# Start-up loads, the DVE statistics-and-mixing chain, w0 loading, last-image column products and basis-turn banks reordered for overlap

A Trainium2 kernel in raw Bass, reviewed for correctness before it was run.

## The reference

~~~python
import numpy as np
import jax
import jax.numpy as jnp
def _softmax(x, axis=-1):
    return jax.nn.softmax(x, axis=axis)
def _gelu(x):
    return jax.nn.gelu(x, approximate=True)
def _silu(x):
    return jax.nn.silu(x)
def _sigmoid(x):
    return jax.nn.sigmoid(x)
def _layernorm(x, axis=-1, eps=1e-5):
    m = jnp.mean(x, axis=axis, keepdims=True)
    v = jnp.var(x, axis=axis, keepdims=True)
    return (x - m) / jnp.sqrt(v + eps)
def _scatter_add(tgt, idx, src, axis=0):
    return tgt.at[idx].add(src)
def _segment_sum(src, seg, n):
    return jax.ops.segment_sum(src, seg, n)
kernel_name = 'mk_conv_preact_d2_conv_nhwc64_e7ce08'
def setup_inputs(seed: int = 0):
    np.random.seed(seed)
    _w = jnp.asarray
    def _rec_inputs():
        import jax
        import jax.numpy as jnp
        _gk = jax.random.key(seed)
        x = -0.000125 + 0.9999 * jax.random.normal(jax.random.fold_in(_gk, 1), (8, 256, 256, 64), jnp.float32)
        return x
    x = _rec_inputs()
    def _L0_conv_setup():
        import jax, jax.numpy as jnp
        import numpy as np
        MODES = 12
        IN_C = 64
        OUT_C = 64
        key = jax.random.key(seed)
        k1, k2, k3 = jax.random.split(key, 3)
        x = jax.random.normal(k1, (8, 256, 256, IN_C), dtype=jnp.float32)
        w_real = jax.random.normal(k2, (IN_C, OUT_C, MODES, MODES), dtype=jnp.float32) * 0.01
        w_imag = jax.random.normal(k3, (IN_C, OUT_C, MODES, MODES), dtype=jnp.float32) * 0.01
        return {'x': x, 'w_real': w_real, 'w_imag': w_imag}
    _L0_conv_all = _L0_conv_setup()
    _L0_conv_in = {k: v for k, v in _L0_conv_all.items() if k in ('w_real', 'w_imag', )}
    del _L0_conv_all
    def _L1_conv_setup():
        import jax, jax.numpy as jnp
        import numpy as np
        M0F, M0B, M1 = (16, 16, 17)
        key = jax.random.key(seed)
        k1, k2, k3 = jax.random.split(key, 3)
        X = jax.random.normal(k1, (16, 128, 128, 64), dtype=jnp.float32)
        kernel_re = jax.random.uniform(k2, (32, 17, 64, 64), dtype=jnp.float32)
        kernel_im = jax.random.uniform(k3, (32, 17, 64, 64), dtype=jnp.float32)
        return {'X': X, 'kernel_re': kernel_re, 'kernel_im': kernel_im}
    _L1_conv_all = _L1_conv_setup()
    _L1_conv_in = {k: v for k, v in _L1_conv_all.items() if k in ('kernel_re', 'kernel_im', )}
    del _L1_conv_all
    return {
        "x": x,
        "L0_conv_w_real": _L0_conv_in["w_real"],
        "L0_conv_w_imag": _L0_conv_in["w_imag"],
        "L1_conv_kernel_re": _L1_conv_in["kernel_re"],
        "L1_conv_kernel_im": _L1_conv_in["kernel_im"],
    }
def reference(x, L0_conv_w_real, L0_conv_w_imag, L1_conv_kernel_re, L1_conv_kernel_im):
    import jax
    import jax.numpy as jnp
    def _L0_conv_ref(x, w_real, w_imag):
        import jax, jax.numpy as jnp
        import numpy as np
        MODES = 12
        IN_C = 64
        OUT_C = 64
        xc = jnp.transpose(x, (0, 3, 1, 2)).astype(jnp.complex64)
        x_ft = jnp.fft.fft2(xc, axes=(-2, -1))
        x_ft = x_ft[:, :, :MODES, :MODES]
        w = w_real + 1j * w_imag
        out_ft = jnp.einsum('bcmn,comn->bomn', x_ft, w)
        B = x.shape[0]
        H, W = (x.shape[1], x.shape[2])
        out_full = jnp.zeros((B, OUT_C, H, W), dtype=jnp.complex64)
        out_full = out_full.at[:, :, :MODES, :MODES].set(out_ft)
        out = jnp.fft.ifft2(out_full, axes=(-2, -1))
        return jnp.transpose(jnp.real(out), (0, 2, 3, 1))
    def _L1_conv_ref(X, kernel_re, kernel_im):
        import jax, jax.numpy as jnp
        import numpy as np
        M0F, M0B, M1 = (16, 16, 17)
        kernel = kernel_re + 1j * kernel_im
        Co = kernel.shape[-2]
        s1, s2 = (X.shape[-3], X.shape[-2])
        Xf = jnp.fft.rfftn(X, axes=(-3, -2), norm='forward')
        Yf = jnp.zeros(Xf.shape[:-1] + (Co,), dtype=Xf.dtype)
        Yf = Yf.at[:, :M0F, :M1].set(jnp.einsum('xyij,bxyj->bxyi', kernel[:M0F, :M1], Xf[:, :M0F, :M1]))
        Yf = Yf.at[:, -M0B:, :M1].set(jnp.einsum('xyij,bxyj->bxyi', kernel[-M0B:, :M1], Xf[:, -M0B:, :M1]))
        return jnp.fft.irfftn(Yf, axes=(-3, -2), s=(s1, s2), norm='forward')
    def _gn(v, G=32, eps=1e-5):
        B_, H_, W_, C_ = v.shape
        g = v.reshape(B_, H_, W_, G, C_ // G)
        m = jnp.mean(g, axis=(1, 2, 4), keepdims=True)
        s = jnp.var(g, axis=(1, 2, 4), keepdims=True)
        return ((g - m) / jnp.sqrt(s + eps)).reshape(v.shape)
    def _ln_c(v, eps=1e-6):
        m = jnp.mean(v, axis=-1, keepdims=True)
        s = jnp.var(v, axis=-1, keepdims=True)
        return (v - m) / jnp.sqrt(s + eps)
    def _ln_t(v, eps=1e-5):
        m = jnp.mean(v, axis=-1, keepdims=True)
        s = jnp.var(v, axis=-1, keepdims=True)
        return (v - m) / jnp.sqrt(s + eps)
    def _to_tokens(v):
        B_, H_, W_, C_ = v.shape
        return v.reshape(B_, H_ * W_, C_)
    def _from_tokens(t, like):
        return t.reshape(like.shape)
    x = x + _L0_conv_ref(_gn(x), L0_conv_w_real, L0_conv_w_imag)
    x = x + _L1_conv_ref(_gn(x), L1_conv_kernel_re, L1_conv_kernel_im)
    return x
_drawn_inputs = setup_inputs
def setup_inputs(seed=0):
    import zlib
    import numpy as np
    out = dict(_drawn_inputs(seed))
    spreads = {}
    factors = {'L0_conv_w_real': 4.281, 'L0_conv_w_imag': 4.268}
    for name, (base, spread) in spreads.items():
        noise = np.random.default_rng([zlib.crc32(name.encode()), seed]).standard_normal(out[name].shape)
        drawn = base * np.exp(spread * noise) if base else spread * noise
        out[name] = jnp.asarray(drawn.astype(out[name].dtype))
    for name, factor in factors.items():
        out[name] = (out[name] * factor).astype(out[name].dtype)
    return out
~~~

## The kernel before

This version passed the check below.

Parts that the change does not touch are left out, as marked.

~~~python
from contextlib import ExitStack
import numpy as np
import concourse.bass as bass
from concourse import mybir
F32 = mybir.dt.float32
F32R = mybir.dt.float32r
ALU = mybir.AluOpType
ACT = mybir.ActivationFunctionType
AX = mybir.AxisListType
B, H, W, C = 8, 256, 256, 64
P = 128
HT = H // P
WF, WH = 2, W // 2
M0 = 12
MR, NR = 17, 17
MX = 2 * (MR - 1)
MODES = MX * NR
NPIX = H * W
G = C // 2
EPS = 1e-5
SLOTS = 8
WS = WH // SLOTS
SLOT = HT * WF * WS * C
WT = 8
TILES = WH // WT
HB = 2 * MR
NE, NO = NR // 2 + 1, NR // 2
CG = 4
GROUPS = C // CG
BANK = 512
CHUNK = 16
CHUNKS = MODES // CHUNK
KG = CHUNK // 4
WIDE = 4
QG = 8
QGROUPS = -(-HB // QG)
PIECES = SLOTS // 2
PW = 2 * WS
ZG = BANK // (WF * PW)
ZGROUPS = C // ZG
FT = SLOTS * HT * WF * 2
PT = FT // PIECES
ZBANKS = (2, 3, 0, 1)
LOW = 64
def columns(names_widths):
    at, out = 0, {}
    for name, width in names_widths:
        out[name] = (at, width)
        at += width
    return out, at
EARLY, EARLY_W = columns([("rows", HT * WF * 2 * HB), ("even", 2 * NE), ("odd", 2 * NO), ("turn", P), ("flip", P),
                          ("flipturn", P), ("minus_j", P), ("place_re", P), ("place_im", P), ("place_conj", P),
                          ("pair", P), ("pair_top", P), ("spread", P), ("ones", 1), ("eps", 1), ("minus_n_top", 1),
                          ("two_top", 1)])
STEPS = ["group_sums", "mean0", "meansq_x", "mean0_sq", "var0", "inv0", "dc0", "staged0", "staged0_dc", "y0_a", "y0_b",
         "seed_n0", "seed", "yh", "yh_dc", "cross", "cross_yh", "add_modes", "add_conj", "quad", "dquad", "mean1",
         "var1_part", "mean1_sq", "var1", "inv1", "inv1n", "dc1"]
AFTER = {name: i + 1 for i, name in enumerate(STEPS)}
LATE, LATE_W = columns([("ident", P)])
BACK, BACK_W = columns([("rows_high", HT * P), ("rows_low", HT * P), ("cols_high", W), ("cols_low", W)])
def rounded(a):
    bits = np.asarray(a, np.float32).view(np.uint32).astype(np.uint64)
    return ((bits + 0x7FF + ((bits >> 12) & 1)) & 0xFFFFF000).astype(np.uint32).view(np.float32).astype(np.float64)
def constants():
    early, late = np.zeros((P, EARLY_W)), np.zeros((P, LATE_W))
    def put(t, where, name, value, row=0):
        a, w = where[name]
# ... lines 68 to 91 left out
    put(early, EARLY, "spread", np.tile(np.kron(np.eye(G), np.ones((1, 2))), (1, 2)) / (2 * NPIX))
# ... lines 93 to 107 left out
def spectral_layers(nc, x, w_re, w_im, k_re, k_im, early_c, late_c, back_c, out):
    ctx = ExitStack()
    with ctx:
        def sem(name):
            return ctx.enter_context(nc.semaphore(name))
        place = [1152]
        def sb(name, width, dtype=F32, at=None):
            here = place[0] if at is None else at
            if at is None:
# ... lines 117 to 129 left out
        banks = ctx.enter_context(nc.psum_tensor("banks", [P, 8, BANK], F32))
        def const(name, rows=P):
            t, where = (early, EARLY) if name in EARLY else (late, LATE)
            a, w = where[name]
            return t[0:rows, a:a + w]
        def split(name, a=0, w=None):
            at, width = BACK[name]
            return back[:, at + a:at + a + (w or width)]
        xs = ring[:, :].rearrange("p (s ht wf w c) -> p s ht wf w c", s=SLOTS, ht=HT, wf=WF, w=WS)
        xpos = ring[:, :].rearrange("p (hf pos g two) -> p hf g pos two", hf=2, g=G, two=2)
        xmv = xm[:, :].rearrange("p (m n b) -> p m n b", n=NR, b=B)
        def part(a, w, rows=P):
            return arena[0:rows, a:a + w], a + w
        rows_f, at = part(0, C * WH, 2 * HB)
# ... lines 144 to 184 left out
        tb = early[0:C, 0:HB * 2 * NR].rearrange("o (m r q n) -> o m r q n", m=MR, r=2, q=2)
        tbf = early[0:C, 0:HB * 2 * NR].rearrange("o (k nb) -> o k nb", k=HB)
        qsv = qs[:, :].rearrange("nb (o k) -> nb o k", k=HB)
        zv = z[:, :].rearrange("p (j wf w o) -> p j wf w o", j=2, wf=WF, w=PW)
        zg_view = z[:, :].rearrange("p (j x o) -> p j o x", j=2, o=C)
        def vec(i, rows=P):
            return small[0:rows, i * B:(i + 1) * B]
        gsum, mean0, mean0_sq, var0, std0, inv0, dc0, quad, dquad = (vec(i) for i in range(9))
        mean1, mean1_sq, var1, std1, inv1, inv1n, meansq_x = (vec(i) for i in range(9, 16))
        consts_loaded, back_loaded = sem("consts_loaded"), sem("back_loaded")
        pads_cleared = sem("pads_cleared")
        x_loaded = [sem(f"x_loaded{s}") for s in range(SLOTS)]
        rows_done, rows_stored = sem("rows_done"), sem("rows_stored")
        turned, turn_stored = sem("turned"), sem("turn_stored")
        cols_done, cols_stored = sem("cols_done"), sem("cols_stored")
        modes_done, modes_stored = sem("modes_done"), sem("modes_stored")
        stats_done, stat_step, sumsq_done = sem("stats_done"), sem("stat_step"), sem("sumsq_done")
        w0_loaded = sem("w0_loaded")
        pe_mix, act_mix, dve_mix = sem("pe_mix"), sem("act_mix"), sem("dve_mix")
        y0_done, y0_stored = sem("y0_done"), sem("y0_stored")
# ... lines 205 to 213 left out
        field_done, added = sem("field_done"), sem("added")
        stored = [sem(f"stored{s}") for s in range(SLOTS)]
        x_dram = x.rearrange("b (ht p) (wf s w) c -> b s ht p wf (w c)", p=P, wf=WF, s=SLOTS)
        out_dram = out.rearrange("b (ht p) (wf s w) c -> b s ht p wf (w c)", p=P, wf=WF, s=SLOTS)
        k_dram = [k.rearrange("x y i j -> (x y i j)").rearrange("(k g p ej) -> k p g ej", g=KG, p=P, ej=2 * C)
                  for k in (k_re, k_im)]
        block = ctx.enter_context(nc.Block())
        @block.sync
        def _(sp):
            sp.dma_start(early[:, :], early_c).then_inc(consts_loaded, 16)
            sp.dma_start(late[:, :], late_c).then_inc(consts_loaded, 16)
            sp.dma_start(back_raw, back_c).then_inc(back_loaded, 16)
            def load_x(b, s):
                for ht in range(HT):
                    src = x_dram[bass.ds(b, 1), s, ht].rearrange("b p wf n -> p (b wf) n")
                    sp.dma_start(xs[:, s, ht].rearrange("p wf w c -> p wf (w c)"), src).then_inc(x_loaded[s], 16)
            for s in range(SLOTS):
                load_x(0, s)
            with sp.Fori(1, B) as b:
                for s in range(SLOTS):
                    sp.wait_ge(rows_done, (b - 1) * TILES + 2 * s + 2)
                    if s % 4 == 0:
                        sp.wait_ge(stats_done, (b - 1) * TILES + 2 * s + 2)
                    load_x(b, s)
            sp.wait_ge(cols_done, B)
            sp.wait_ge(turned, B * GROUPS)
            sp.dma_start(w0v[0:C], w_re.rearrange("c o m n -> c o (m n)")).then_inc(w0_loaded, 16)
            sp.dma_start(w0v[C:P], w_im.rearrange("c o m n -> c o (m n)")).then_inc(w0_loaded, 16)
            def load_k(k, i):
                for ri in range(2):
                    src = k_dram[ri][k] if isinstance(k, int) else \
                        k_dram[ri][bass.ds(k, 1)].rearrange("k p g ej -> p (k g) ej")
                    sp.dma_start(rawv[:, i, :, ri].rearrange("p g e j -> p g (e j)"), src).then_inc(k_loaded[i], 16)
            sp.wait_ge(y0_done, 5)
            load_k(0, 0)
            load_k(1, 1)
            with sp.Fori(1, CHUNKS // 2) as kk:
                for i in range(2):
                    sp.wait_ge(regrouped_act, (kk - 1) * 2 + i + 1)
                    sp.wait_ge(regrouped_dve, (kk - 1) * 2 + i + 1)
                    load_k(2 * kk + i, i)
            def write_out(b, s, k):
                for ht in range(HT):
                    sp.wait_ge(added, k * FT + (s * HT + ht + 1) * (FT // SLOTS // HT))
                    dst = out_dram[bass.ds(b, 1), s, ht].rearrange("b p wf n -> p (b wf) n")
                    sp.dma_start(dst, xs[:, s, ht].rearrange("p wf w c -> p wf (w c)")).then_inc(stored[s], 16)
            def image(k, b, again):
                for s in range(SLOTS):
                    write_out(b, s, k)
                    if again and s >= 2:
                        sp.wait_ge(stored[s - 2], k * 32 + 32)
                        load_x(k, s - 2)
                if again:
                    for s in (SLOTS - 2, SLOTS - 1):
                        sp.wait_ge(stored[s], k * 32 + 32)
                        load_x(k, s)
            image(0, B - 1, True)
# ... lines 271 to 273 left out
            for s in range(SLOTS):
                sp.wait_ge(stored[s], B * 32)
        @block.tensor
        def _(pe):
            row_basis = const("rows").rearrange("p (ht wf k) -> p ht wf k", ht=HT, wf=WF)
            def row_product(b, t, i):
                ht, wf = i // WF, i % WF
                if i == 0:
                    pe.wait_ge(x_loaded[t // 2], b * 32 + 32)
                    if not (isinstance(b, int) and b == 0 and t < 4):
                        pe.wait_ge(rows_stored, b * TILES + t - 3)
                last = nc.tensor.matmul(banks[0:2 * HB, t % 4], row_basis[:, ht, wf],
                                        xs[:, t // 2, ht, wf, (t % 2) * WT:(t % 2 + 1) * WT, :],
                                        start=(i == 0), stop=(i == HT * WF - 1))
                if i == HT * WF - 1:
                    last.then_inc(rows_done, 1)
            def turn_group(b, g, first):
                if g == 0:
                    pe.wait_ge(rows_stored, b * TILES + TILES)
                if not first:
                    pe.wait_ge(turn_stored, b * GROUPS + g - 1)
                    if g < 2:
                        pe.wait_ge(modes_stored, b * 2)
                elif g >= 2:
                    pe.wait_ge(turn_stored, g - 1)
                for j in range(CG):
                    last = nc.tensor.transpose(banks[:, 4 + g % 2, j * 2 * HB:(j + 1) * 2 * HB],
                                               rows_f[:, g * CG + j, :], const("ident")[0:2 * HB, 0:2 * HB])
                last.then_inc(turned, 1)
            def column_mode(b, i, first):
                if i == 0:
                    pe.wait_ge(turn_stored, b * GROUPS + GROUPS)
                    if not first:
                        pe.wait_ge(cols_stored, b * 2)
                odd, m = i // MR, i % MR
                name, width = (("even", 2 * NE), ("odd", 2 * NO))[odd]
                last = nc.tensor.matmul(banks[:, 6 + odd, m * width:(m + 1) * width],
                                        rows_t[:, i * 2 * C:(i + 1) * 2 * C], const(name), start=True, stop=True)
                if i == 2 * MR - 1:
                    last.then_inc(cols_done, 1)
            def complex_modes(b):
                pe.wait_ge(cols_stored, b * 2 + 2)
                for minus, mats in ((0, ("ident", "turn")), (1, ("flip", "flipturn"))):
                    for q in range(2):
                        src = cols_fv[:, q, 16:0:-1, :] if minus else cols_fv[:, q, 0:16, :]
                        last = nc.tensor.matmul(banks[:, 4 + minus, 0:MODES // 2], const(mats[q]), src,
                                                start=(q == 0), stop=(q == 1))
                    last.then_inc(modes_done, 1)
            pe.wait_ge(consts_loaded, 32)
            for t in range(TILES):
                for i in range(4):
                    row_product(0, t, i)
            def forward(b, first):
                for t in range(4):
                    for i in range(4):
                        row_product(b, t, i)
                        turn_group(b - 1, t * 4 + i, first)
                ahead = 2 * MR - 7 * 4
                for i in range(ahead):
                    column_mode(b - 1, i, first)
                for t in range(4, TILES):
                    for i in range(4):
                        row_product(b, t, i)
                        if t < 11:
                            column_mode(b - 1, ahead + (t - 4) * 4 + i, first)
                    if t == 12:
                        complex_modes(b - 1)
            forward(1, True)
            with pe.Fori(2, B) as b:
                forward(b, False)
            for g in range(GROUPS):
                turn_group(B - 1, g, False)
            for i in range(2 * MR):
                column_mode(B - 1, i, False)
            complex_modes(B - 1)
            pe.wait_ge(sumsq_done, B)
            pe.wait_ge(cols_stored, 2 * B)
            for b in range(B):
                last = nc.tensor.matmul(banks[0:G, 6, b:b + 1], sumsqv[:, b, :], const("ones"), start=True, stop=True)
            last.then_inc(pe_mix, 1)
            pe.wait_ge(modes_stored, 2 * B)
            nc.tensor.matmul(banks[:, 7, 0:B], const("pair_top"), xm[:, 0:B], start=True, stop=True)
            pe.wait_ge(dve_mix, AFTER["group_sums"])
            nc.tensor.matmul(banks[:, 7, B:2 * B], const("spread", G), gsum[0:G], start=True, stop=True
                             ).then_inc(pe_mix, 1)
            pe.wait_ge(dve_mix, AFTER["staged0_dc"])
            for t in range(3):
                nc.tensor.matmul(banks[:, t, 0:48 * B], const("minus_j"), xs0f[:, t * 48:(t + 1) * 48, 0, :],
                                 start=True, stop=True).then_inc(pe_mix, 1)
            pe.wait_ge(w0_loaded, 32)
            for t in range(5):
                f0, f1 = t * 32, min(t * 32 + 32, L0)
                pe.wait_ge(act_mix, 2 + (f1 - 1) // 48)
                for f in reversed(range(f0, f1)):
                    a = max(f0, f - WIDE + 1)
                    last = nc.tensor.matmul(banks[0:C, 3 + t, (a - f0) * 2 * B:(f + 1 - f0) * 2 * B], w0v[:, :, f],
                                            xs0f[:, a:f + 1], start=True, stop=True)
                last.then_inc(y0_done, 1)
            pe.wait_ge(y0_stored, 3)
            pe.wait_ge(dve_mix, AFTER["y0_b"])
            for t in range(3):
                for v, name in enumerate(("place_re", "place_im")):
                    nc.tensor.matmul(banks[:, t, 0:48 * B], const(name, C), y0f[:, t * 48:(t + 1) * 48, v, :],
                                     start=(v == 0), stop=(v == 1))
            for v, name in enumerate(("place_re", "place_conj")):
                last = nc.tensor.matmul(banks[:, 3, 0:(M0 - 1) * B], const(name, C),
                                        y0v[:, M0 - 1:0:-1, 0, v * B:(v + 1) * B], start=(v == 0), stop=(v == 1))
            last.then_inc(pe_mix, 1)
            pe.wait_ge(dve_mix, AFTER["dquad"])
            nc.tensor.matmul(banks[:, 4, 0:B], const("pair_top"), xm[:, 0:B], start=True, stop=True)
            nc.tensor.matmul(banks[:, 4, B:2 * B], const("pair"), dquad, start=True, stop=True).then_inc(pe_mix, 1)
            def prepare(k, i, reused):
                pe.wait_ge(regrouped_act, k + 1)
# ... lines 387 to 390 left out
                for e in range(2):
                    for g in range(KG):
                        last = nc.tensor.transpose(banks[:, 2 * i + e, g * P:(g + 1) * P], raw2v[:, i, g, e, :],
                                                   const("ident"))
                    last.then_inc(kt_done, 1)
                pe.wait_ge(staged, k + 1)
                if reused:
# ... lines 398 to 400 left out
            def mix(k, i, reused):
# ... lines 402 to 406 left out
                for f in reversed(range(CHUNK)):
                    a = max(0, f - WIDE + 1)
                    last = nc.tensor.matmul(banks[0:C, 6 + i, a * 2 * B:(f + 1) * 2 * B], ktv[:, i, f],
                                            xstv[:, i, a:f + 1], start=True, stop=True)
                last.then_inc(mixed, 1)
            prepare(0, 0, False)
            prepare(1, 1, False)
# ... lines 414 to 421 left out
            prepare(CHUNKS - 1, 1, True)
            mix(CHUNKS - 2, 0, True)
            mix(CHUNKS - 1, 1, True)
            def turn_basis(k, j, first=False):
                if j == 0:
                    pe.wait_ge(tb_ready, k + 1)
                if j >= 2:
                    pe.wait_ge(q_low, k * QGROUPS + j - 1)
                a = j * QG * 2 * NR
                last = nc.tensor.matmul(banks[:, j % 2, 0:C], early[0:C, a:a + P], const("ident")[0:C, 0:C],
                                        start=True, stop=True)
                for c in range(1, min(QG, HB - j * QG)):
                    last = nc.tensor.transpose(banks[0:2 * NR, j % 2, c * C:(c + 1) * C], tbf[:, j * QG + c, :],
                                               const("ident")[0:C, 0:C])
                last.then_inc(q_done, 1)
            def columns_group(k, n, first=False):
                j, zg = n // ZGROUPS, n % ZGROUPS
                if n == 0:
                    pe.wait_ge(q_low, k * QGROUPS + QGROUPS)
                if first and n == 0:
                    pe.wait_ge(pads_cleared, 1)
                    pe.wait_ge(split_ready, 1)
                if not (first and n < 4):
                    pe.wait_ge(z_low, k * PIECES * ZGROUPS + n - 3)
                for c in range(ZG):
                    for part in ("high", "low"):
                        where = split("cols_" + part).rearrange("nb (wf w) -> nb wf w", wf=WF)
                        last = nc.tensor.matmul(banks[0:HB, ZBANKS[n % 4], c * WF * PW:(c + 1) * WF * PW],
                                                qsv[:, zg * ZG + c, :], where[:, :, j * PW:(j + 1) * PW],
                                                start=(part == "high"), stop=(part == "low"))
                last.then_inc(z_done, 1)
            def rows_tile(k, t, first=False):
                j, s, ht, wf, wh = t // PT, t // 8, t // 4 % 2, t // 2 % 2, t % 2
                if t % PT == 0:
# ... lines 456 to 461 left out
                for part in ("high", "low"):
                    last = nc.tensor.matmul(banks[:, 4 + t % 4, :], split("rows_" + part, ht * P, P),
                                            zv[:, j % 2, wf, w_at:w_at + WT, :],
                                            start=(part == "high"), stop=(part == "low"))
                last.then_inc(field_done, 1)
            def inverse(k, first, more):
                for t in range(FT):
                    j, i = t // PT, t % PT
# ... lines 470 to 487 left out
        def _(act):
            def store_rows(b, t, reused):
                act.wait_ge(rows_done, b * TILES + t + 1)
                if reused and t == 0:
                    act.wait_ge(turned, b * GROUPS)
                nc.scalar.copy(rows_f[:, :, t * WT:(t + 1) * WT].rearrange("k c w -> k w c"),
                               banks[0:2 * HB, t % 4, :].rearrange("k (w c) -> k w c", c=C)).then_inc(rows_stored, 1)
            def store_turned(b, g, reused):
                act.wait_ge(turned, b * GROUPS + g + 1)
                if reused and g == 0:
                    act.wait_ge(cols_done, b)
                nc.scalar.copy(rows_tv[:, :, g * CG:(g + 1) * CG].rearrange("w k c -> w c k"),
                               banks[:, 4 + g % 2, 0:CG * 2 * HB].rearrange("w (c k) -> w c k", c=CG)
                               ).then_inc(turn_stored, 1)
            def store_columns(b, reused):
                act.wait_ge(cols_done, b + 1)
                if reused:
                    act.wait_ge(modes_done, 2 * b)
                for odd, n in ((0, NE), (1, NO)):
                    nc.scalar.copy(cols_fv[:, :, :, odd::2].rearrange("p q m n -> p m q n"),
                                   banks[:, 6 + odd, 0:MR * 2 * n].rearrange("p (m q n) -> p m q n", m=MR, q=2)
                                   ).then_inc(cols_stored, 1)
            def store_modes(b):
                act.wait_ge(modes_done, 2 * b + 2)
                for minus in range(2):
                    dst = xm[:, :].rearrange("p (f b) -> p f b", b=B)[:, minus * MODES // 2:(minus + 1) * MODES // 2,
                                                                     bass.ds(b, 1)]
                    nc.scalar.copy(dst, banks[:, 4 + minus, 0:MODES // 2].rearrange("p (f b) -> p f b", b=1)
                                   ).then_inc(modes_stored, 1)
            act.wait_ge(back_loaded, 16)
            nc.scalar.copy(back[:, :], back_raw).then_inc(split_ready, 1)
            for t in range(TILES):
                store_rows(0, t, False)
            def forward(b, first):
                for g in range(GROUPS):
                    store_turned(b - 1, g, not first)
                for t in range(11):
                    store_rows(b, t, True)
                store_columns(b - 1, not first)
                for t in range(11, 13):
                    store_rows(b, t, True)
# ... lines 529 to 537 left out
            store_modes(B - 1)
            act.wait_ge(dve_mix, AFTER["var0"])
            nc.scalar.activation(std0, var0, ACT.Sqrt, bias=const("eps")).then_inc(act_mix, 1)
            for t in range(3):
                act.wait_ge(pe_mix, 3 + t)
                nc.scalar.copy(xs0f[:, t * 48:(t + 1) * 48, 1, :],
                               banks[:, t, 0:48 * B].rearrange("p (f b) -> p f b", b=B)).then_inc(act_mix, 1)
            for t, n in ((0, 32), (2, 32), (4, 16)):
                act.wait_ge(y0_done, t + 1)
                nc.scalar.copy(y0[:, t * BANK:t * BANK + n * 2 * B], banks[0:C, 3 + t, 0:n * 2 * B]
                               ).then_inc(y0_stored, 1)
            act.wait_ge(dve_mix, AFTER["var1"])
            nc.scalar.activation(std1, var1, ACT.Sqrt, bias=const("eps")).then_inc(act_mix, 1)
            def regroup(k, i, loads, reused):
                act.wait_ge(k_loaded[i], loads * 32)
                if reused:
                    act.wait_ge(kt_done, 2 * k - 2)
                nc.scalar.copy(raw2v[:, i, :, :, 0:C], rawv[:, i, :, 0]).then_inc(regrouped_act, 1)
            def prepare(k, i, reused):
                act.wait_ge(kt_done, 2 * k + 1)
                if reused:
                    act.wait_ge(mixed, k - 1)
                nc.scalar.copy(ktv[:, i, :, 0::2], banks[:, 2 * i, :].rearrange("p (f i) -> p f i", f=CHUNK)
                               ).then_inc(kt_act, 1)
                act.wait_ge(turned_done, k + 1)
                nc.scalar.copy(xstv[:, i, :, 1, :], banks[:, 4 + i, 0:CHUNK * B].rearrange("p (f b) -> p f b", b=B)
                               ).then_inc(turned_stored, 1)
            act.wait_ge(pe_mix, 6)
            act.wait_ge(dve_mix, AFTER["dquad"])
            regroup(0, 0, 1, False)
            regroup(1, 1, 1, False)
            prepare(0, 0, False)
            regroup(2, 0, 2, True)
            prepare(1, 1, False)
            with act.Fori(1, CHUNKS // 2 - 1) as kk:
                regroup(2 * kk + 1, 1, kk + 1, True)
                prepare(2 * kk, 0, True)
# ... lines 575 to 577 left out
            prepare(CHUNKS - 2, 0, True)
            prepare(CHUNKS - 1, 1, True)
            def turned_high(k, j):
                n = min(QG, HB - j * QG)
                act.wait_ge(q_done, k * QGROUPS + j + 1)
                nc.scalar.copy(qsv[0:2 * NR, :, j * QG:j * QG + n].rearrange("nb o k -> nb k o"),
                               banks[0:2 * NR, j % 2, 0:n * C].rearrange("nb (k o) -> nb k o", o=C)
                               ).then_inc(q_high, 1)
            def columns_high(k, n):
                j, zg = n // ZGROUPS, n % ZGROUPS
                act.wait_ge(z_done, k * PIECES * ZGROUPS + n + 1)
                nc.scalar.copy(zg_view[0:HB, j % 2, zg * ZG:(zg + 1) * ZG, :],
                               banks[0:HB, ZBANKS[n % 4], :].rearrange("p (o x) -> p o x", o=ZG)).then_inc(z_high, 1)
            def inverse(k, more):
                for n in range(ZGROUPS, PIECES * ZGROUPS):
                    columns_high(k, n)
                if more:
                    for j in range(QGROUPS):
                        turned_high(k + 1, j)
                    for n in range(ZGROUPS):
                        columns_high(k + 1, n)
            act.wait_ge(pads_cleared, 1)
            for j in range(QGROUPS):
                turned_high(0, j)
            act.wait_ge(pads_cleared, 2)
            for n in range(ZGROUPS):
                columns_high(0, n)
            act.wait_ge(pads_cleared, 3)
            inverse(0, True)
            with act.Fori(1, B - 1) as k:
# ... lines 608 to 610 left out
        def _(pool):
            pool.wait_ge(y0_done, 5)
            nc.gpsimd.memset(res, 0.0).then_inc(res_cleared, 1)
            pool.wait_ge(staged, CHUNKS)
            nc.gpsimd.memset(qs[:, :].bitcast(F32), 0.0).then_inc(pads_cleared, 1)
# ... lines 616 to 620 left out
        def _(dve):
            def statistics(b):
                for hf in range(2):
                    for s in range(4 * hf, 4 * hf + 4):
                        dve.wait_ge(x_loaded[s], b * 32 + 32)
                    for g in range(G):
                        last = nc.vector.bn_stats(bnv[:, hf, g, :], xpos[:, hf, g])
                    last.then_inc(stats_done, TILES // 2)
                dve.wait_ge(stats_done, b * TILES + TILES)
                nc.vector.tensor_tensor(sqa.rearrange("p (x y) -> p x y", y=2), bns[:, :, :, 1], bns[:, :, :, 1],
                                        ALU.mult).then_inc(stat_step, 1)
                dve.wait_ge(stat_step, 2 * b + 1)
                nc.vector.scalar_tensor_tensor(sqb.rearrange("p (x y) -> p x y", y=2),
                                               sqa.rearrange("p (x y) -> p x y", y=2), float(SLOTS // 2 * SLOT // C),
                                               bns[:, :, :, 2], ALU.mult, ALU.add).then_inc(stat_step, 1)
                dve.wait_ge(stat_step, 2 * b + 2)
                nc.vector.tensor_reduce(sumsqv[:, bass.ds(b, 1), :].rearrange("p b g -> p (b g)"),
                                        sqb.rearrange("p (hf g eo) -> p g hf eo", hf=2, g=G), AX.XY,
                                        ALU.add).then_inc(sumsq_done, 1)
            with dve.Fori(0, B) as b:
                statistics(b)
            done = [0]
            def step(name, ins):
                done[0] += 1
                assert AFTER[name] == done[0]
                ins.then_inc(dve_mix, 1)
            def after(name):
                dve.wait_ge(dve_mix, AFTER[name])
            v = nc.vector
            dve.wait_ge(pe_mix, 1)
# ... lines 651 to 663 left out
            step("staged0", v.tensor_tensor(xs0v[:, :, :, 0, :], xmv[:, 0:M0, 0:M0, :],
                                            inv0.rearrange("p (m n b) -> p m n b", m=1, n=1
                                                           ).broadcast_to([P, M0, M0, B]), ALU.mult))
            after("staged0")
            step("staged0_dc", v.tensor_tensor(xs0[:, 0:B], dc0, inv0, ALU.mult))
            for t, name in ((1, "y0_a"), (3, "y0_b")):
                dve.wait_ge(y0_done, t + 1)
                step(name, v.tensor_copy(y0[:, t * BANK:(t + 1) * BANK], banks[0:C, 3 + t, :]))
            dve.wait_ge(y0_stored, 3)
            dve.wait_ge(res_cleared, 1)
            after("y0_b")
            resm = res.rearrange("p (m n vb) -> p m n vb", m=MX, n=NR)
            step("seed_n0", v.tensor_scalar(resm[:, 0:M0, 0, :], y0v[:, :, 0, :], 1.0 / NPIX, None, ALU.mult))
            step("seed", v.tensor_scalar(resm[:, 0:M0, 1:M0, :], y0v[:, :, 1:M0, :], 0.5 / NPIX, None, ALU.mult))
            dve.wait_ge(pe_mix, 6)
            step("yh", v.tensor_copy(yh.rearrange("p (t f) -> p t f", t=3), banks[:, 0:3, 0:48 * B]))
            after("yh")
            step("yh_dc", v.tensor_scalar(yh[:, 0:B], banks[:, 0, 0:B], const("two_top"), None, ALU.mult))
            after("yh_dc")
            xsel = xmv[:, 0:M0, 0:M0, :].rearrange("p m n b -> p m (n b)")
            yhm = yh.rearrange("p (m nb) -> p m nb", m=M0)
            step("cross", v.scalar_tensor_tensor(tmp.rearrange("p (m nb) -> p m nb", m=M0), xsel, 2.0, yhm,
                                                 ALU.mult, ALU.add))
            after("cross")
            step("cross_yh", v.tensor_tensor(tmp, tmp, yh, ALU.mult))
            step("add_modes", v.tensor_tensor(xsel, xsel, yhm, ALU.add))
            step("add_conj", v.tensor_tensor(xmv[:, MX - M0 + 1:MX, 0, :], xmv[:, MX - M0 + 1:MX, 0, :],
                                             banks[:, 3, 0:(M0 - 1) * B].rearrange("p (m b) -> p m b", b=B), ALU.add))
            after("add_conj")
            step("quad", v.tensor_reduce(quad, tmp.rearrange("p (f b) -> p b f", b=B), AX.X, ALU.add))
            after("quad")
            step("dquad", v.scalar_tensor_tensor(dquad, quad, 2.0, tmp[:, 0:B], ALU.mult, ALU.subtract))
            dve.wait_ge(pe_mix, 7)
            step("mean1", v.tensor_copy(mean1, banks[:, 4, 0:B]))
            step("var1_part", v.scalar_tensor_tensor(inv1, banks[:, 4, B:2 * B], 1.0 / NPIX, meansq_x, ALU.mult,
                                                     ALU.add))
            after("var1_part")
            step("mean1_sq", v.tensor_tensor(mean1_sq, mean1, mean1, ALU.mult))
            after("mean1_sq")
            step("var1", v.tensor_tensor(var1, inv1, mean1_sq, ALU.subtract))
            dve.wait_ge(act_mix, 5)
            step("inv1", v.reciprocal(inv1, std1))
            after("inv1")
            step("inv1n", v.tensor_scalar(inv1n, inv1, 1.0 / NPIX, None, ALU.mult))
            step("dc1", v.scalar_tensor_tensor(xm[:, 0:B], mean1, const("minus_n_top"), xm[:, 0:B], ALU.mult,
                                               ALU.add))
            after("dc1")
            xf = xm[:, :].rearrange("p (f b) -> p f b", b=B)
            def regroup(k, i, loads, reused):
                dve.wait_ge(k_loaded[i], loads * 32)
                if reused:
# ... lines 715 to 726 left out
            def add_up(k, i):
                dve.wait_ge(mixed, k + 1)
                dst = resf[:, bass.ds(k * CHUNK, CHUNK), :]
                v.tensor_tensor(dst, dst, banks[0:C, 6 + i, 0:CHUNK * 2 * B].rearrange("p (f vb) -> p f vb", f=CHUNK),
                                ALU.add).then_inc(summed, 1)
            regroup(0, 0, 1, False)
            regroup(1, 1, 1, False)
# ... lines 734 to 759 left out
            def bases(k, b):
# ... lines 761 to 771 left out
                v.tensor_tensor(inner[:, :, 0], inner[:, :, 0], plus, ALU.add)
                v.tensor_tensor(inner[:, :, 1, 0], inner[:, :, 1, 0], plus[:, :, 1], ALU.add)
                v.tensor_tensor(inner[:, :, 1, 1], inner[:, :, 1, 1], plus[:, :, 0], ALU.subtract
                                ).then_inc(tb_ready, 1)
            def turned_low(k, j):
                n = min(QG, HB - j * QG)
                dve.wait_ge(q_high, k * QGROUPS + j + 1)
                part = qsv[:, :, j * QG:j * QG + n].rearrange("nb o k -> nb k o")
                v.tensor_tensor(part[LOW:LOW + 2 * NR], banks[0:2 * NR, j % 2, 0:n * C].rearrange(
                    "nb (k o) -> nb k o", o=C), part[0:2 * NR].bitcast(F32), ALU.subtract).then_inc(q_low, 1)
            def columns_low(k, n):
                j, zg = n // ZGROUPS, n % ZGROUPS
                dve.wait_ge(z_high, k * PIECES * ZGROUPS + n + 1)
                part = zg_view[:, j % 2, zg * ZG:(zg + 1) * ZG, :]
                v.tensor_tensor(part[LOW:LOW + HB], banks[0:HB, ZBANKS[n % 4], :].rearrange("p (o x) -> p o x", o=ZG),
                                part[0:HB].bitcast(F32), ALU.subtract).then_inc(z_low, 1)
            def add_field(k, t):
                s, ht, wf, wh = t // 8, t // 4 % 2, t // 2 % 2, t % 2
# ... lines 790 to 795 left out
            def image(k, more):
                for t in range(FT):
                    j, i = t // PT, t % PT
                    if more and t == PT:
                        dve.wait_ge(q_done, k * QGROUPS + QGROUPS)
                        bases(k + 1, k)
                    add_field(k, t)
# ... lines 803 to 821 left out
_INS = ["x", "L0_conv_w_real", "L0_conv_w_imag", "L1_conv_kernel_re", "L1_conv_kernel_im"]
def kernel(**inputs):
# ... lines 824 to 831 left out
    args = [nc.dram_tensor(f"in_{n}", a.shape, _mybir.dt.from_np(a.dtype), kind="ExternalInput").ap()
            for n, a in arrays.items()]
    out = nc.dram_tensor("out_0", (B, H, W, C), _mybir.dt.float32, kind="ExternalOutput").ap()
# ... lines 835 to 838 left out
~~~

## The change

The change shortens the serial stretches of a two-layer spectral convolution. The row basis is loaded alone so the first row products start early, and the back-transform constants arrive after the first image. The first-layer weights load in two parts as `rows_f` and `rows_t` fall free, and the last column products stream 128 columns. On DVE, only the DC part of the mode update stays ahead of `quad` and `dquad`; `add_modes` and the seeds move in front of the wait for `pe_mix` 7, and the remaining mode additions move behind `inv1n`. The basis turns rotate over four PSUM banks instead of two.

~~~diff
--- before.py
+++ after.py
@@ -51,11 +51,11 @@
 EARLY, EARLY_W = columns([("rows", HT * WF * 2 * HB), ("even", 2 * NE), ("odd", 2 * NO), ("turn", P), ("flip", P),
                           ("flipturn", P), ("minus_j", P), ("place_re", P), ("place_im", P), ("place_conj", P),
                           ("pair", P), ("pair_top", P), ("spread", P), ("ones", 1), ("eps", 1), ("minus_n_top", 1),
                           ("two_top", 1)])
-STEPS = ["group_sums", "mean0", "meansq_x", "mean0_sq", "var0", "inv0", "dc0", "staged0", "staged0_dc", "y0_a", "y0_b",
-         "seed_n0", "seed", "yh", "yh_dc", "cross", "cross_yh", "add_modes", "add_conj", "quad", "dquad", "mean1",
-         "var1_part", "mean1_sq", "var1", "inv1", "inv1n", "dc1"]
+STEPS = ["group_sums", "mean0", "meansq_x", "mean0_sq", "var0", "inv0", "dc0", "staged0", "staged0_dc", "y0_a",
+         "y0_b", "yh", "yh_dc", "cross", "cross_yh", "add_dc", "quad", "dquad", "add_modes", "seed_n0", "seed",
+         "mean1", "var1_part", "mean1_sq", "var1", "inv1", "inv1n", "add_n0", "add_conj", "dc1"]
 AFTER = {name: i + 1 for i, name in enumerate(STEPS)}
 LATE, LATE_W = columns([("ident", P)])
 BACK, BACK_W = columns([("rows_high", HT * P), ("rows_low", HT * P), ("cols_high", W), ("cols_low", W)])
 def rounded(a):
@@ -190,9 +190,9 @@
         def vec(i, rows=P):
             return small[0:rows, i * B:(i + 1) * B]
         gsum, mean0, mean0_sq, var0, std0, inv0, dc0, quad, dquad = (vec(i) for i in range(9))
         mean1, mean1_sq, var1, std1, inv1, inv1n, meansq_x = (vec(i) for i in range(9, 16))
-        consts_loaded, back_loaded = sem("consts_loaded"), sem("back_loaded")
+        row_basis_loaded, consts_loaded, back_loaded = sem("row_basis_loaded"), sem("consts_loaded"), sem("back_loaded")
         pads_cleared = sem("pads_cleared")
         x_loaded = [sem(f"x_loaded{s}") for s in range(SLOTS)]
         rows_done, rows_stored = sem("rows_done"), sem("rows_stored")
         turned, turn_stored = sem("turned"), sem("turn_stored")
@@ -219,27 +219,32 @@
                   for k in (k_re, k_im)]
         block = ctx.enter_context(nc.Block())
         @block.sync
         def _(sp):
-            sp.dma_start(early[:, :], early_c).then_inc(consts_loaded, 16)
-            sp.dma_start(late[:, :], late_c).then_inc(consts_loaded, 16)
-            sp.dma_start(back_raw, back_c).then_inc(back_loaded, 16)
+            a = EARLY["rows"][1]
+            sp.dma_start(early[:, 0:a], early_c[:, 0:a]).then_inc(row_basis_loaded, 16)
             def load_x(b, s):
                 for ht in range(HT):
                     src = x_dram[bass.ds(b, 1), s, ht].rearrange("b p wf n -> p (b wf) n")
                     sp.dma_start(xs[:, s, ht].rearrange("p wf w c -> p wf (w c)"), src).then_inc(x_loaded[s], 16)
-            for s in range(SLOTS):
+            load_x(0, 0)
+            load_x(0, 1)
+            sp.dma_start(early[:, a:], early_c[:, a:]).then_inc(consts_loaded, 16)
+            sp.dma_start(late[:, :], late_c).then_inc(consts_loaded, 16)
+            for s in range(2, SLOTS):
                 load_x(0, s)
+            sp.dma_start(back_raw, back_c).then_inc(back_loaded, 16)
             with sp.Fori(1, B) as b:
                 for s in range(SLOTS):
                     sp.wait_ge(rows_done, (b - 1) * TILES + 2 * s + 2)
                     if s % 4 == 0:
                         sp.wait_ge(stats_done, (b - 1) * TILES + 2 * s + 2)
                     load_x(b, s)
-            sp.wait_ge(cols_done, B)
-            sp.wait_ge(turned, B * GROUPS)
-            sp.dma_start(w0v[0:C], w_re.rearrange("c o m n -> c o (m n)")).then_inc(w0_loaded, 16)
-            sp.dma_start(w0v[C:P], w_im.rearrange("c o m n -> c o (m n)")).then_inc(w0_loaded, 16)
+            over_rows = C * WH // L0
+            for a, e, used, count in ((0, over_rows, turned, B * GROUPS), (over_rows, C, cols_done, B)):
+                sp.wait_ge(used, count)
+                for rows, w in ((slice(0, C), w_re), (slice(C, P), w_im)):
+                    sp.dma_start(w0v[rows, a:e], w.rearrange("c o m n -> c o (m n)")[:, a:e]).then_inc(w0_loaded, 16)
             def load_k(k, i):
                 for ri in range(2):
                     src = k_dram[ri][k] if isinstance(k, int) else \
                         k_dram[ri][bass.ds(k, 1)].rearrange("k p g ej -> p (k g) ej")
@@ -299,17 +304,19 @@
                 for j in range(CG):
                     last = nc.tensor.transpose(banks[:, 4 + g % 2, j * 2 * HB:(j + 1) * 2 * HB],
                                                rows_f[:, g * CG + j, :], const("ident")[0:2 * HB, 0:2 * HB])
                 last.then_inc(turned, 1)
-            def column_mode(b, i, first):
+            def column_mode(b, i, first, wide=False):
                 if i == 0:
                     pe.wait_ge(turn_stored, b * GROUPS + GROUPS)
                     if not first:
                         pe.wait_ge(cols_stored, b * 2)
                 odd, m = i // MR, i % MR
                 name, width = (("even", 2 * NE), ("odd", 2 * NO))[odd]
-                last = nc.tensor.matmul(banks[:, 6 + odd, m * width:(m + 1) * width],
-                                        rows_t[:, i * 2 * C:(i + 1) * 2 * C], const(name), start=True, stop=True)
+                streamed = P if wide else width
+                last = nc.tensor.matmul(banks[:, 6 + odd, m * width:m * width + streamed],
+                                        rows_t[:, i * 2 * C:(i + 1) * 2 * C],
+                                        early[:, EARLY[name][0]:EARLY[name][0] + streamed], start=True, stop=True)
                 if i == 2 * MR - 1:
                     last.then_inc(cols_done, 1)
             def complex_modes(b):
                 pe.wait_ge(cols_stored, b * 2 + 2)
@@ -318,9 +325,9 @@
                         src = cols_fv[:, q, 16:0:-1, :] if minus else cols_fv[:, q, 0:16, :]
                         last = nc.tensor.matmul(banks[:, 4 + minus, 0:MODES // 2], const(mats[q]), src,
                                                 start=(q == 0), stop=(q == 1))
                     last.then_inc(modes_done, 1)
-            pe.wait_ge(consts_loaded, 32)
+            pe.wait_ge(row_basis_loaded, 16)
             for t in range(TILES):
                 for i in range(4):
                     row_product(0, t, i)
             def forward(b, first):
@@ -337,15 +344,16 @@
                         if t < 11:
                             column_mode(b - 1, ahead + (t - 4) * 4 + i, first)
                     if t == 12:
                         complex_modes(b - 1)
+            pe.wait_ge(consts_loaded, 32)
             forward(1, True)
             with pe.Fori(2, B) as b:
                 forward(b, False)
             for g in range(GROUPS):
                 turn_group(B - 1, g, False)
             for i in range(2 * MR):
-                column_mode(B - 1, i, False)
+                column_mode(B - 1, i, False, wide=True)
             complex_modes(B - 1)
             pe.wait_ge(sumsq_done, B)
             pe.wait_ge(cols_stored, 2 * B)
             for b in range(B):
@@ -359,9 +367,9 @@
             pe.wait_ge(dve_mix, AFTER["staged0_dc"])
             for t in range(3):
                 nc.tensor.matmul(banks[:, t, 0:48 * B], const("minus_j"), xs0f[:, t * 48:(t + 1) * 48, 0, :],
                                  start=True, stop=True).then_inc(pe_mix, 1)
-            pe.wait_ge(w0_loaded, 32)
+            pe.wait_ge(w0_loaded, 64)
             for t in range(5):
                 f0, f1 = t * 32, min(t * 32 + 32, L0)
                 pe.wait_ge(act_mix, 2 + (f1 - 1) // 48)
                 for f in reversed(range(f0, f1)):
@@ -424,15 +432,15 @@
             mix(CHUNKS - 1, 1, True)
             def turn_basis(k, j, first=False):
                 if j == 0:
                     pe.wait_ge(tb_ready, k + 1)
-                if j >= 2:
-                    pe.wait_ge(q_low, k * QGROUPS + j - 1)
+                if j >= 4:
+                    pe.wait_ge(q_low, k * QGROUPS + j - 3)
                 a = j * QG * 2 * NR
-                last = nc.tensor.matmul(banks[:, j % 2, 0:C], early[0:C, a:a + P], const("ident")[0:C, 0:C],
+                last = nc.tensor.matmul(banks[:, j % 4, 0:C], early[0:C, a:a + P], const("ident")[0:C, 0:C],
                                         start=True, stop=True)
                 for c in range(1, min(QG, HB - j * QG)):
-                    last = nc.tensor.transpose(banks[0:2 * NR, j % 2, c * C:(c + 1) * C], tbf[:, j * QG + c, :],
+                    last = nc.tensor.transpose(banks[0:2 * NR, j % 4, c * C:(c + 1) * C], tbf[:, j * QG + c, :],
                                                const("ident")[0:C, 0:C])
                 last.then_inc(q_done, 1)
             def columns_group(k, n, first=False):
                 j, zg = n // ZGROUPS, n % ZGROUPS
@@ -513,12 +521,12 @@
                     dst = xm[:, :].rearrange("p (f b) -> p f b", b=B)[:, minus * MODES // 2:(minus + 1) * MODES // 2,
                                                                      bass.ds(b, 1)]
                     nc.scalar.copy(dst, banks[:, 4 + minus, 0:MODES // 2].rearrange("p (f b) -> p f b", b=1)
                                    ).then_inc(modes_stored, 1)
+            for t in range(TILES):
+                store_rows(0, t, False)
             act.wait_ge(back_loaded, 16)
             nc.scalar.copy(back[:, :], back_raw).then_inc(split_ready, 1)
-            for t in range(TILES):
-                store_rows(0, t, False)
             def forward(b, first):
                 for g in range(GROUPS):
                     store_turned(b - 1, g, not first)
                 for t in range(11):
@@ -562,9 +570,9 @@
                 act.wait_ge(turned_done, k + 1)
                 nc.scalar.copy(xstv[:, i, :, 1, :], banks[:, 4 + i, 0:CHUNK * B].rearrange("p (f b) -> p f b", b=B)
                                ).then_inc(turned_stored, 1)
             act.wait_ge(pe_mix, 6)
-            act.wait_ge(dve_mix, AFTER["dquad"])
+            act.wait_ge(dve_mix, AFTER["seed"])
             regroup(0, 0, 1, False)
             regroup(1, 1, 1, False)
             prepare(0, 0, False)
             regroup(2, 0, 2, True)
@@ -580,9 +588,9 @@
             def turned_high(k, j):
                 n = min(QG, HB - j * QG)
                 act.wait_ge(q_done, k * QGROUPS + j + 1)
                 nc.scalar.copy(qsv[0:2 * NR, :, j * QG:j * QG + n].rearrange("nb o k -> nb k o"),
-                               banks[0:2 * NR, j % 2, 0:n * C].rearrange("nb (k o) -> nb k o", o=C)
+                               banks[0:2 * NR, j % 4, 0:n * C].rearrange("nb (k o) -> nb k o", o=C)
                                ).then_inc(q_high, 1)
             def columns_high(k, n):
                 j, zg = n // ZGROUPS, n % ZGROUPS
                 act.wait_ge(z_done, k * PIECES * ZGROUPS + n + 1)
@@ -668,14 +676,8 @@
             step("staged0_dc", v.tensor_tensor(xs0[:, 0:B], dc0, inv0, ALU.mult))
             for t, name in ((1, "y0_a"), (3, "y0_b")):
                 dve.wait_ge(y0_done, t + 1)
                 step(name, v.tensor_copy(y0[:, t * BANK:(t + 1) * BANK], banks[0:C, 3 + t, :]))
-            dve.wait_ge(y0_stored, 3)
-            dve.wait_ge(res_cleared, 1)
-            after("y0_b")
-            resm = res.rearrange("p (m n vb) -> p m n vb", m=MX, n=NR)
-            step("seed_n0", v.tensor_scalar(resm[:, 0:M0, 0, :], y0v[:, :, 0, :], 1.0 / NPIX, None, ALU.mult))
-            step("seed", v.tensor_scalar(resm[:, 0:M0, 1:M0, :], y0v[:, :, 1:M0, :], 0.5 / NPIX, None, ALU.mult))
             dve.wait_ge(pe_mix, 6)
             step("yh", v.tensor_copy(yh.rearrange("p (t f) -> p t f", t=3), banks[:, 0:3, 0:48 * B]))
             after("yh")
             step("yh_dc", v.tensor_scalar(yh[:, 0:B], banks[:, 0, 0:B], const("two_top"), None, ALU.mult))
@@ -685,15 +687,19 @@
             step("cross", v.scalar_tensor_tensor(tmp.rearrange("p (m nb) -> p m nb", m=M0), xsel, 2.0, yhm,
                                                  ALU.mult, ALU.add))
             after("cross")
             step("cross_yh", v.tensor_tensor(tmp, tmp, yh, ALU.mult))
-            step("add_modes", v.tensor_tensor(xsel, xsel, yhm, ALU.add))
-            step("add_conj", v.tensor_tensor(xmv[:, MX - M0 + 1:MX, 0, :], xmv[:, MX - M0 + 1:MX, 0, :],
-                                             banks[:, 3, 0:(M0 - 1) * B].rearrange("p (m b) -> p m b", b=B), ALU.add))
-            after("add_conj")
+            step("add_dc", v.tensor_tensor(xm[:, 0:B], xm[:, 0:B], yh[:, 0:B], ALU.add))
             step("quad", v.tensor_reduce(quad, tmp.rearrange("p (f b) -> p b f", b=B), AX.X, ALU.add))
             after("quad")
             step("dquad", v.scalar_tensor_tensor(dquad, quad, 2.0, tmp[:, 0:B], ALU.mult, ALU.subtract))
+            step("add_modes", v.tensor_tensor(xmv[:, 0:M0, 1:M0, :], xmv[:, 0:M0, 1:M0, :],
+                                              yhm[:, :, B:].rearrange("p m (n b) -> p m n b", b=B), ALU.add))
+            dve.wait_ge(y0_stored, 3)
+            dve.wait_ge(res_cleared, 1)
+            resm = res.rearrange("p (m n vb) -> p m n vb", m=MX, n=NR)
+            step("seed_n0", v.tensor_scalar(resm[:, 0:M0, 0, :], y0v[:, :, 0, :], 1.0 / NPIX, None, ALU.mult))
+            step("seed", v.tensor_scalar(resm[:, 0:M0, 1:M0, :], y0v[:, :, 1:M0, :], 0.5 / NPIX, None, ALU.mult))
             dve.wait_ge(pe_mix, 7)
             step("mean1", v.tensor_copy(mean1, banks[:, 4, 0:B]))
             step("var1_part", v.scalar_tensor_tensor(inv1, banks[:, 4, B:2 * B], 1.0 / NPIX, meansq_x, ALU.mult,
                                                      ALU.add))
@@ -704,8 +710,11 @@
             dve.wait_ge(act_mix, 5)
             step("inv1", v.reciprocal(inv1, std1))
             after("inv1")
             step("inv1n", v.tensor_scalar(inv1n, inv1, 1.0 / NPIX, None, ALU.mult))
+            step("add_n0", v.tensor_tensor(xmv[:, 1:M0, 0, :], xmv[:, 1:M0, 0, :], yhm[:, 1:, 0:B], ALU.add))
+            step("add_conj", v.tensor_tensor(xmv[:, MX - M0 + 1:MX, 0, :], xmv[:, MX - M0 + 1:MX, 0, :],
+                                             banks[:, 3, 0:(M0 - 1) * B].rearrange("p (m b) -> p m b", b=B), ALU.add))
             step("dc1", v.scalar_tensor_tensor(xm[:, 0:B], mean1, const("minus_n_top"), xm[:, 0:B], ALU.mult,
                                                ALU.add))
             after("dc1")
             xf = xm[:, :].rearrange("p (f b) -> p f b", b=B)
@@ -776,9 +785,9 @@
             def turned_low(k, j):
                 n = min(QG, HB - j * QG)
                 dve.wait_ge(q_high, k * QGROUPS + j + 1)
                 part = qsv[:, :, j * QG:j * QG + n].rearrange("nb o k -> nb k o")
-                v.tensor_tensor(part[LOW:LOW + 2 * NR], banks[0:2 * NR, j % 2, 0:n * C].rearrange(
+                v.tensor_tensor(part[LOW:LOW + 2 * NR], banks[0:2 * NR, j % 4, 0:n * C].rearrange(
                     "nb (k o) -> nb k o", o=C), part[0:2 * NR].bitcast(F32), ALU.subtract).then_inc(q_low, 1)
             def columns_low(k, n):
                 j, zg = n // ZGROUPS, n % ZGROUPS
                 dve.wait_ge(z_high, k * PIECES * ZGROUPS + n + 1)
~~~

## The check

The check is the build for the chip, then a run in the instruction-level simulator with its race detector on. The run must end, and the outputs must be finite and agree with the reference within bounds. The ways it can end:

A. it passes
B. a data race: two accesses to the same memory (SBUF, PSUM or DRAM) that nothing orders, a PSUM bank conflict among them
C. a semaphore race: a wait that different increments can meet, or an increment or clear that is not ordered with a wait and can change what the wait sees
D. deadlock or hang: instructions wait on each other for ever, whether the build finds the cycle, the simulator stops, or the run times out
E. NaN or inf turns up in an output or on the way
F. wrong values: finite, but they differ from the reference by more than the check allows
G. a read of memory that was never written or still holds another tile's data, or an access out of bounds
H. the build refuses the kernel: no space, an operand or instruction that the hardware rules do not allow, or a check of the builder such as low-precision accumulation
I. the chip stops the program with an error

## The review, before the run

**DVE chain (highest risk).** `STEPS` has 30 names, and the code issues its visible steps in that order, so the `AFTER` assertion holds. The mode update is split into `add_dc` (m=0, n=0), `add_modes` (n 1..11) and `add_n0` (m 1..11, n=0). Each of the 144 modes is added once, and the shapes [P,12,11,8] and [P,11,8] match.

Same-engine read-after-write is the concern. Every visible dependent pair in the old chain had a wait on DVE's own semaphore, even with other instructions between. `mean1` was followed by `var1_part`, yet `after("var1_part")` still stood before `mean1_sq`. The old `quad` had `after("add_conj")` in front, which also covered `cross_yh`.

The new order is `after("cross")`, `cross_yh` writing `tmp`, `add_dc`, then `quad` reading all of `tmp`.
- `after("cross")` waits for `dve_mix` >= 14.
- `cross_yh` is step 15, `add_dc` 16 and `quad` 17.
- No wait lies between 14 and the read, so nothing shows that increment 15 has happened.

The Trainium skill's VectorE page says the pipeline drain is not a visibility fence, and that a same-engine read-after-write needs a semaphore. It also reports that one intervening DVE op removed the stale read on silicon, so values may come out right. That is timing, not an ordering edge a race detector can follow. `add_dc` does not touch `tmp`.

Other DVE pairs:
- `dquad` reads `quad` and `tmp` behind `after("quad")`: safe.
- The seeds lost `after("y0_b")`, but `after("quad")` (17) covers step 11. `y0_stored` and `res_cleared` are still awaited.
- `dc1` reads `xm[:, 0:B]` from step 16, long covered. PE's read of it is closed by `pe_mix` 7.
- PE waits for `dquad` (18), which includes `add_dc`. The concurrent `add_modes` does not touch `xm[:, 0:B]`.

**Later reads of `yh` and bank 3.** `add_n0` and `add_conj` now come after `var1`. PE's `prepare(1, 1)` rewrites bank 3, but it needs DVE's half of `raw2v`, which is regrouped after `after("dc1")`. The wait itself is in lines not shown. ACT's `regroup` waits only up to `var1` (25), while `add_n0` (28) still reads `yh`. If `raw2` shares arena bytes with `yh`, that is a second race; the layout is not shown.

**Start-up.** `early[:, 0:272]` has its own semaphore, and of the loads image 0 row products need only that and `x_loaded`; from t = 4 on they also wait for `rows_stored`. `consts_loaded` still gets 32 and is awaited before `forward(1, True)`. Later ACT and DVE readers inherit the order through PE. The `back` copy now follows the 16 `store_rows`. This is safe if `back_raw` does not lie under `rows_f`, `rows_t` or the buffers that DVE's `statistics` writes; that it still precedes `store_turned` on ACT's queue is no ordering by itself. `split_ready` still guards PE.

**w0.** `over_rows` = 8192 // 144 = 56, so the first part ends at column 8064, inside `rows_f`, assuming `w0` starts at arena offset 0. `turned` >= 128 frees `rows_f` and `cols_done` >= 8 frees `rows_t`. Four DMAs give 64, and PE waits for 64.

**Wide column products.** The last write ends at 16*18+128 = 416 (even) or 384 (odd), within a bank. Ascending `m` overwrites each spill, so block `m` is written last by product `m`. The extra moving columns are loaded constants. ACT reads after `cols_done`.

**Four turn banks.** The five groups use banks 0,1,2,3,0. Group 4 waits for `q_low` >= 5k+1, which frees bank 0. ACT and DVE use the same `j % 4`. `columns_group` starts after `q_low` 5k+5. Reuse across images depends on the hidden interleave, where the last piece presumably waits for all `z_low`. The waits are only looser, so no new cycle appears.

**Numerics.** The arithmetic is unchanged apart from order.

Least trusted: `quad` reading `tmp` with no wait for `cross_yh`.

A 0.20, B 0.70, C 0.01, D 0.02, E 0.01, F 0.02, G 0.02, H 0.02, I 0.00

Forecast: B.

## The result

The version failed with a data race.

~~~text
RaceCondition: Single-core race (core 0)
READ(arena_52) without proper synchronization with prior op WRITE(arena_52) which is DVE instruction #551, but this READ is only synchronized with DVE instructions through #550.
Prior Instruction I-5125 : DVE TensorTensor wait:S[dve_mix]>=14 out=[dt.float32@arena_52_set+14976:[[16896, 128], [1, 1152]]] in=[dt.float32@arena_52_set+14976:[[16896, 128], [1, 1152]], dt.float32@arena_52_set+13824:[[16896, 128], [1, 1152]]] op=AluOpType.mult  update:S[dve_mix]++1
Current Instruction I-5127 : DVE TensorReduce out=[dt.float32@small_57_set+56:[[128, 128], [1, 8]]] in=[dt.float32@arena_52_set+14976:[[16896, 128], [1, 8], [8, 144]]] op=AluOpType.add axis=AxisListType.X  update:S[dve_mix]++1
~~~

## The repair

A later version passed the same check. Against the failing version:

~~~diff
--- before.py
+++ after.py
@@ -683,18 +683,19 @@
             step("yh_dc", v.tensor_scalar(yh[:, 0:B], banks[:, 0, 0:B], const("two_top"), None, ALU.mult))
             after("yh_dc")
             xsel = xmv[:, 0:M0, 0:M0, :].rearrange("p m n b -> p m (n b)")
             yhm = yh.rearrange("p (m nb) -> p m nb", m=M0)
             step("cross", v.scalar_tensor_tensor(tmp.rearrange("p (m nb) -> p m nb", m=M0), xsel, 2.0, yhm,
                                                  ALU.mult, ALU.add))
             after("cross")
             step("cross_yh", v.tensor_tensor(tmp, tmp, yh, ALU.mult))
             step("add_dc", v.tensor_tensor(xm[:, 0:B], xm[:, 0:B], yh[:, 0:B], ALU.add))
+            after("add_dc")
             step("quad", v.tensor_reduce(quad, tmp.rearrange("p (f b) -> p b f", b=B), AX.X, ALU.add))
             after("quad")
             step("dquad", v.scalar_tensor_tensor(dquad, quad, 2.0, tmp[:, 0:B], ALU.mult, ALU.subtract))
             step("add_modes", v.tensor_tensor(xmv[:, 0:M0, 1:M0, :], xmv[:, 0:M0, 1:M0, :],
                                               yhm[:, :, B:].rearrange("p m (n b) -> p m n b", b=B), ALU.add))
             dve.wait_ge(y0_stored, 3)
             dve.wait_ge(res_cleared, 1)
             resm = res.rearrange("p (m n vb) -> p m n vb", m=MX, n=NR)
             step("seed_n0", v.tensor_scalar(resm[:, 0:M0, 0, :], y0v[:, :, 0, :], 1.0 / NPIX, None, ALU.mult))
~~~

## Why

The fault is the missing wait between the writer and the reader of `tmp`. After the change the code reads, in order: `after("cross")`, then `step("cross_yh", v.tensor_tensor(tmp, tmp, yh, ALU.mult))`, then `step("add_dc", ...)`, then `step("quad", v.tensor_reduce(quad, tmp.rearrange("p (f b) -> p b f", b=B), AX.X, ALU.add))`.

Each `step` puts one increment on `dve_mix`, and `AFTER[name]` is the place of the step in `STEPS`. In the new list `cross` is 14, `cross_yh` 15, `add_dc` 16 and `quad` 17. The last wait before `quad` is `after("cross")`, that is `dve_mix` >= 14. That value says nothing about increment 15.

The tool message matches this count. The prior instruction is a `TensorTensor` with `op=AluOpType.mult` and `wait:S[dve_mix]>=14`, which writes 1152 columns at offset 14976; this is `cross_yh`. The current instruction is the `TensorReduce`, which reads 8 by 144 elements from the same offset and shows no wait; this is `quad`. The checker says the read is synchronized only through DVE instruction #550, while the write is #551. DVE's queue order does not count as completion, and `add_dc` in between neither writes `tmp` nor waits.

The old chain was safe by way of a differently named wait. There `cross_yh` was 17, `add_modes` 18, `add_conj` 19 and `quad` 20, with `after("add_conj")` directly before `quad`. `quad` does not read what `add_conj` writes. Its need was for 17, and a wait for 19 covered it.

The change moved `add_conj` to place 29. Its wait could not stay, because a wait for 29 before step 17 would wait for steps behind it on the same engine. The wait went away and nothing took over the `cross_yh` to `quad` edge.

The repair adds one line, `after("add_dc")`, between `add_dc` and `quad`. It waits for `dve_mix` >= 16. In the lines shown the increments of `dve_mix` come one per step from DVE, so 16 includes the completion of `cross_yh` at 15. This is a real ordering edge: it cures the race rather than hiding it. By the same count `after("cross_yh")`, a wait for 15, would be the smallest count that covers the write, given that DVE's increments land in order; not run.

The other parts of the change have nothing to do with this failure: split `early` loads, two-part `w0`, wide column products, four turn banks, the later `back` copy, and the moved seeds. The repair leaves all of them as they were and passes the check. That also settles the review's conditional worries about `yh` and `raw2`, `back_raw` and `rows_f`, and the start of `w0`, as far as this check can see them.

The evidence does not settle whether the failing version's numbers would have been wrong, since the run stopped at the race.

## On a chip

The missing order is real: the Trainium skill's VectorE page says the drain after each Vector instruction does not make a same-engine read-after-write safe, and reports stale reads measured on trn2. The same page says one intervening DVE instruction removed the stale read in its measurements, and `add_dc`, only 8 columns wide, stands between here, so harm on a chip is possible but not shown (not run).

## The review in hindsight

The review was right in letter, place and cause. The deciding step was to ask, for each dependent pair, which wait covers the writer's increment, and to put numbers on it: "`cross_yh` is step 15, `add_dc` 16 and `quad` 17", against a last wait at 14. The tool printed the same pair and the same `wait:S[dve_mix]>=14`.

It also saw that the removed `after("add_conj")` "also covered `cross_yh`", which explains how the edge was lost. It kept the skill's remark about an intervening instruction apart from what a race detector accepts, and so did not talk itself out of the finding.

Its second suspicion, `add_n0` reading `yh` after ACT's `regroup` may start, was stated as depending on a layout not shown. The passing repair keeps that order, so it was not a fault under this check.

## What to carry to other kernels

When a step is moved later in a counted semaphore chain, look at every wait that names it: the wait may also have covered earlier steps that a following instruction reads. For each read after the move, find the writer's count and the largest count awaited before the read, and, where one engine makes all the increments in order, require the second to be at least the first or name another wait or an explicit drain that orders the pair. On VectorE an unrelated instruction in between is not an ordering edge for the race detector, and queue order is no completion signal.
